# A change to a kernel

A Trainium2 kernel in Tile for eight cores. Each change is traced through the code before it is run; then its result is given, and at the end why.

## The inputs

From the reference program:

~~~python
kernel_name = 'mk_cond_resid_d2_seqx_r4_64bf8c'
~~~

The reference program's inputs, by name, type and shape, before any split over the cores:

~~~text
x: bfloat16 [16, 256, 512]
cond_2048: bfloat16 [16, 512]
L0_cond_W_emb: bfloat16 [512, 1024]
L0_cond_b_emb: bfloat16 [1024]
L0_cond_g_norm: bfloat16 [512]
L0_cond_W_qkv: bfloat16 [512, 1536]
L0_cond_g_q: bfloat16 [32]
L0_cond_g_k: bfloat16 [32]
L0_cond_W_out: bfloat16 [512, 512]
L1_cond_W_ih: bfloat16 [512, 1536]
L1_cond_W_hh: bfloat16 [512, 1536]
L1_cond_b_ih: bfloat16 [1536]
L1_cond_b_hh: bfloat16 [1536]
~~~

## The kernel

This version passes the check below.

~~~python
import concourse.bass as bass
import concourse.tile as tile
from concourse import mybir
AF = mybir.ActivationFunctionType
ALU = mybir.AluOpType
AX = mybir.AxisListType
BF = mybir.dt.bfloat16
F32 = mybir.dt.float32
ET = mybir.EngineType
T = 256
BLK = 64
BLOCKS = [(0, 32), (32, 32), (64, 64), (128, 64), (192, 64)]
OUTS = [(0, 64), (64, 64), (128, 64), (192, 48), (240, 16)]
PE_ORDER = [(1, 1), (1, 0), (1, 3), (0, 0), (0, 1), (3, 1), (0, 2), (2, 1), (3, 0), (3, 3), (2, 3), (2, 0), (0, 3), (3, 2), (1, 2), (2, 2)]
TWIN = (2, 3)
REP = 20
def input_shard_spec():
    b = ("core_a", "core_b", "hbm")
    return {"x": (b, None, None), "cond_2048": (b, None)}
def plan_scan(order, steps, tau=25.0):
    stream = [(t, k, m) for t in range(steps) for (k, m) in order]
    seen = []
    for k, m in order:
        if m not in seen:
            seen.append(m)
    loads = [(t, m) for t in range(steps) for m in seen]
    h_av = {(0, k): 0.0 for k in range(4)}
    free = {(t, m): 0.0 for m in range(4) for t in range(1 + (m in TWIN))}
    begun, count = set(), {}
    act_q, dve_q, plan = [(0.0, (0, 3, m), "cp", 0, m) for m in range(4)], [], []
    pe = act = dve = 0.0
    i = 0
    def soonest(q, at):
        return min((((max(x[0], at), x[1]), x) for x in q), default=None)
    while True:
        moved = False
        while i < len(stream):
            t, k, m = stream[i]
            if (t, k) not in h_av or ((t, m) not in begun and (t, m) not in free):
                break
            due = max(pe, h_av[(t, k)])
            for x in loads[:6]:
                if x == (t, m) or (x[0] <= t and x in free and max(pe, free[x]) + tau <= due + 3):
                    at = max(pe, free[x])
                    plan.append((at, "id", x[0], x[1], 0))
                    begun.add(x)
                    pe = at + tau
            loads = [x for x in loads[:8] if x not in begun] + loads[8:]
            at = max(pe, h_av[(t, k)])
            plan.append((at, "mm", t, m, k))
            pe = at + 3 * tau
            count[(t, m)] = count.get((t, m), 0) + 1
            if count[(t, m)] == 4:
                act_q.append((at + 2 * tau + 199, (t, 1, m), "sig", t, m))
            i += 1
            moved = True
        ca, cd = soonest(act_q, act), soonest(dve_q, dve)
        if ca is None and cd is None:
            if not moved:
                break
            continue
        if cd is None or (ca is not None and ca[0][0] <= cd[0][0]):
            at, x = ca[0][0], ca[1]
            act_q.remove(x)
            op, t, m = x[2:]
            plan.append((at, op, t, m, 0))
            act = at + DUR[op]
            if op == "sig":
                dve_q.append((at + 206, (t, 1, m), "s1", t, m))
            elif op == "tanh":
                dve_q.append((at + 206, (t, 0, m), "s2", t, m))
                free[(t + 1 + (m in TWIN), m)] = at + 216
        else:
            at, x = cd[0][0], cd[1]
            dve_q.remove(x)
            op, t, m = x[2:]
            plan.append((at, op, t, m, 0))
            dve = at + DUR[op]
            if op == "s1":
                act_q.append((at + 196, (t, 0, m), "tanh", t, m))
            else:
                h_av[(t + 1, m)] = at + 210
                if t + 1 < steps:
                    act_q.append((at + 200, (t + 1, 3, m), "cp", t + 1, m))
    return sorted(plan, key=lambda x: x[0])
DUR = {"id": 25.0, "mm": 75.0, "sig": 54, "tanh": 53, "cp": 95, "s1": 61, "s2": 61}
ENG = {"id": "PE", "mm": "PE", "sig": "ACT", "tanh": "ACT", "cp": "ACT", "s1": "DVE", "s2": "DVE"}
def fill_gaps(plan, chains):
    busy = {e: [] for e in ("PE", "ACT", "DVE")}
    for at, op, t, m, k in plan:
        busy[ENG[op]].append((at, at + DUR[op]))
    gaps = {}
    for e, iv in busy.items():
        g = [[b[0], c[0]] for b, c in zip([(0, iv[0][0])] + iv, iv) if False]
        for p, q in zip(iv, iv[1:]):
            if q[0] - p[1] > 20:
                g.append([p[1], q[0]])
        g.append([iv[-1][1], 1e12])
        gaps[e] = g
    ptr = {e: 0 for e in gaps}
    placed = []
    turn = 0
    for start, items in chains:
        end = []
        if items[0][0] == "PE":
            start = max(start, turn)
        for eng, dur, deps, emit in items:
            ready = max([start] + [end[i] + lat for i, lat in deps])
            if eng == "FREE":
                end.append(ready + dur)
                placed.append((ready, emit))
                continue
            i = ptr[eng]
            while True:
                lo, hi = gaps[eng][i]
                at = max(lo, ready)
                if at + dur <= hi:
                    break
                i += 1
            ptr[eng] = i
            gaps[eng][i][0] = at + dur
            placed.append((at, emit))
            end.append(at + dur)
        if items[0][0] == "PE":
            turn = max(end) + 250
    return placed
def kernel(tc, ins, outs):
    nc = tc.nc
    out = outs[0]
    V, S, P, G = nc.vector, nc.scalar, nc.tensor, nc.gpsimd
    def mm(o, l, r, start, stop, **kw):
        P.matmul(o, l, r, start=start, stop=stop, skip_group_check=True, **kw)
    with tc.sbuf_pool(name="keep", bufs=1) as kp:
        xt = kp.tile([128, 4, 512], BF, name="xt")
        nc.sync.dma_start(out=xt[:], in_=ins["x"].rearrange("b (h p) d -> p (b h) d", p=128))
        S.preload_act_table_set("natural_log_exp_and_others")
        ident = kp.tile([128, 128], BF, name="ident")
        rows = kp.tile([48, 128], BF, name="rows")
        G.memset(rows[:], 0.0)
        G.memset(ident[:], 0.0)
        G.affine_select(out=ident[:], in_=ident[:], compare_op=ALU.not_equal, fill=1.0, base=0,
                        pattern=[[-1, 128]], channel_multiplier=1)
        whh = kp.tile([128, 4, 12, 128], BF, name="whh")
        wih = kp.tile([128, 4, 12, 128], BF, name="wih")
        wout = kp.tile([128, 4, 512], BF, name="wout")
        x1 = kp.tile([128, 4, T, 2], BF, name="x1")
        gi = kp.tile([128, T, 4, 10], BF, name="gi")
        hist = kp.tile([128, T, 4, 6], BF, name="hist")
        h0 = kp.tile([128, 4, 2], BF, name="h0")
        vec = kp.tile([128, 48], F32, name="vec")
        bsum = kp.tile([128, 12], F32, name="bsum")
        oT = kp.tile([128, 4, 512], BF, name="oT")
        with tc.sbuf_pool(name="pro", bufs=1) as pr, tc.sbuf_pool(name="work", bufs=3) as wk, \
                tc.psum_pool(name="bkp", bufs=4) as bp, tc.psum_pool(name="scp", bufs=2) as sp:
            def bank(name, dt=F32, cols=512, rows=128):
                return bp.tile([rows, cols], dt, name=name, tag="bk")
            wemb = pr.tile([128, 4, 1024], BF, name="wemb")
            nc.scalar.dma_start(out=wemb[:], in_=ins["L0_cond_W_emb"].rearrange("(k p) c -> p k c", p=128))
            nc.sync.dma_start(out=rows[36:44, :], in_=ins["cond_2048"].rearrange("b (g p) -> (b g) p", p=128))
            nc.sync.dma_start(out=rows[24:32, :], in_=ins["L0_cond_b_emb"].rearrange("(g p) -> g p", p=128))
            nc.sync.dma_start(out=rows[32:36, :], in_=ins["L0_cond_g_norm"].rearrange("(g p) -> g p", p=128))
            nc.scalar.dma_start(out=rows[44:45, :].rearrange("a (r d) -> a r d", r=4),
                        in_=ins["L0_cond_g_q"].rearrange("(a r d) -> a r d", a=1, r=1).to_broadcast([1, 4, 32]))
            nc.scalar.dma_start(out=rows[45:46, :].rearrange("a (r d) -> a r d", r=4),
                        in_=ins["L0_cond_g_k"].rearrange("(a r d) -> a r d", a=1, r=1).to_broadcast([1, 4, 32]))
            nc.scalar.dma_start(out=rows[0:12, :], in_=ins["L1_cond_b_ih"].rearrange("(g p) -> g p", p=128))
            nc.scalar.dma_start(out=rows[12:24, :], in_=ins["L1_cond_b_hh"].rearrange("(g p) -> g p", p=128))
            wqkv = pr.tile([128, 4, 1536], BF, name="wqkv")
            for j in range(3):
                nc.sync.dma_start(out=wqkv[:, :, 512 * j:512 * j + 512],
                                  in_=ins["L0_cond_W_qkv"][:, 512 * j:512 * j + 512].rearrange("(k p) c -> p k c", p=128))
            nc.sync.dma_start(out=wout[:], in_=ins["L0_cond_W_out"].rearrange("(k p) c -> p k c", p=128))
            nc.sync.dma_start(out=wih[:], in_=ins["L1_cond_W_ih"].rearrange("(k p) (g c) -> p k g c", p=128, g=12))
            nc.sync.dma_start(out=whh[:], in_=ins["L1_cond_W_hh"].rearrange("(k p) (g c) -> p k g c", p=128, g=12))
            blk = pr.tile([128, 8, 32], BF, name="blk")
            G.memset(blk[:], 1.0 / 32)
            G.affine_select(out=blk[:], in_=blk[:], compare_op=ALU.is_ge, fill=0.0, base=0,
                            pattern=[[128, 8], [-32, 32]], channel_multiplier=1)
            G.affine_select(out=blk[:], in_=blk[:], compare_op=ALU.is_ge, fill=0.0, base=31,
                            pattern=[[-128, 8], [32, 32]], channel_multiplier=-1)
            spread = pr.tile([32, 8, 4, 32], BF, name="spread")
            G.memset(spread[:], 0.0)
            G.affine_select(out=spread[:], in_=spread[:], compare_op=ALU.not_equal, fill=1.0, base=0,
                            pattern=[[-4, 8], [-1, 4], [0, 32]], channel_multiplier=1)
            sel = pr.tile([128, 128], BF, name="sel")
            G.memset(sel[:], 0.0)
            for g in range(4):
                G.memset(sel[32 * g:32 * g + 1, :], 1.0)
            ones = pr.tile([128, 32], BF, name="ones")
            G.memset(ones[:], 1.0)
            mts = []
            for i in range(3):
                mt = pr.tile([128, 2, 128], BF, name=f"mt{i}")
                G.memset(mt[:], 0.0)
                mts.append(mt)
            tv = bank("tv", BF, 128)
            P.transpose(tv[:, 0:48], rows[:], ident[0:48, 0:48])
            V.tensor_copy(vec[:], tv[:, 0:48])
            condT = pr.tile([128, 4, 2], BF, name="condT")
            V.tensor_copy(condT[:], vec[:, 36:44].rearrange("p (b k) -> p k b", b=2))
            ss = pr.tile([128, 4], F32, name="ss")
            junk = pr.tile([128, 512], BF, name="junk")
            for i in range(4):
                S.activation(junk[:], xt[:, i, :], AF.Square, accum_out=ss[:, i:i + 1])
            rs = pr.tile([128, 4], F32, name="rs")
            V.tensor_scalar(rs[:], ss[:], 1.0 / 512, 1e-6, ALU.mult, ALU.add)
            S.activation(rs[:], rs[:], AF.Ln)
            S.activation(rs[:], rs[:], AF.Exp, scale=-0.5)
            xs = pr.tile([128, 4, 512], BF, name="xs")
            for i in range(4):
                V.tensor_scalar(xs[:, i, :], xt[:, i, :], rs[:, i:i + 1], None, ALU.mult)
            em = bank("em", F32, 16)
            for c in range(8):
                for k in range(4):
                    mm(em[:, 2 * c:2 * c + 2], wemb[:, k, 128 * c:128 * c + 128], condT[:, k, :], c == 0 and k == 0, k == 3)
            e1 = pr.tile([128, 8, 2], F32, name="e1")
            V.tensor_tensor(e1[:], em[:].rearrange("p (c b) -> p c b", b=2), vec[:, 24:32].unsqueeze(2).to_broadcast([128, 8, 2]), ALU.add)
            aa = pr.tile([128, 4, 2], F32, name="aa")
            V.scalar_tensor_tensor(aa[:], e1[:, 0:4, :], 1.0, vec[:, 32:36].unsqueeze(2).to_broadcast([128, 4, 2]), ALU.add, ALU.mult)
            xn = pr.tile([128, 4, 512], BF, name="xn")
            for k in range(4):
                xp = bank("xp", BF)
                for i in range(4):
                    P.transpose(xp[:, 128 * i:128 * i + 128], xs[:, i, 128 * k:128 * k + 128], ident[:])
                V.tensor_scalar(xn[:, k, 0:256], xp[:, 0:256], aa[:, k, 0:1], e1[:, 4 + k, 0:1], ALU.mult, ALU.add)
                S.activation(xn[:, k, 256:512], xp[:, 256:512], AF.Identity, bias=e1[:, 4 + k, 1:2], scale=aa[:, k, 1:2])
            gq = pr.tile([128, 2], F32, name="gq")
            V.tensor_scalar(gq[:, 0:1], vec[:, 44:45], 32.0 ** -0.5, None, ALU.mult)
            V.tensor_copy(gq[:, 1:2], vec[:, 45:46])
            V.tensor_copy(h0[:], condT[:])
            V.tensor_tensor(bsum[:, 0:8], vec[:, 0:8], vec[:, 12:20], ALU.add)
            V.tensor_scalar(bsum[:, 4:8], bsum[:, 4:8], -1.0, None, ALU.mult)
            V.tensor_copy(bsum[:, 8:12], vec[:, 8:12])
            G.memset(gi[:, :, :, 4:10:3], 0.0)
            for m in range(4):
                G.tensor_copy(gi[:, :, m, 5:9:3], vec[:, 20 + m:21 + m].unsqueeze(1).to_broadcast([128, T, 2]))
            for k in range(4):
                G.tensor_scalar(wih[:, k, 4:8, :], wih[:, k, 4:8, :], -1.0, None, ALU.mult)
            for k in range(4):
                G.tensor_scalar(whh[:, k, 4:8, :], whh[:, k, 4:8, :], -1.0, None, ALU.mult)
            qraw = pr.tile([128, 8, 512], BF, name="qraw")
            sq = pr.tile([128, 8, 512], BF, name="sq")
            qk = pr.tile([128, 8, 512], BF, name="qk")
            vt = pr.tile([128, 4, 512], BF, name="vt")
            def project(c):
                pq = bank("pq")
                for k in range(4):
                    mm(pq[:], wqkv[:, k, 128 * c:128 * c + 128], xn[:, k, :], k == 0, k == 3)
                V.tensor_copy(qraw[:, c, :], pq[:])
                S.activation(sq[:, c, :], pq[:], AF.Square)
            def values(i):
                pv = bank("pv")
                for k in range(4):
                    mm(pv[:], xn[:, k, 128 * i:128 * i + 128], wqkv[:, k, 1024:1536], k == 0, k == 3)
                S.activation(vt[:, i, :], pv[:], AF.Copy)
            def norms(cs):
                nrm = bank("nrm", F32, 512, 32)
                for n, c in enumerate(cs):
                    mm(nrm[:], blk[:, c, :], sq[:, c, :], n == 0, n == len(cs) - 1)
                rq = wk.tile([32, 512], F32, name="rq")
                rqb = wk.tile([32, 512], BF, name="rqb")
                V.tensor_scalar(rq[:], nrm[:], 1e-6, None, ALU.add)
                S.activation(rq[:], rq[:], AF.Ln)
                S.activation(rqb[:], rq[:], AF.Exp, scale=-0.5)
                return rqb
            def normed(c, rqb):
                pb = bank("pb")
                mm(pb[:], spread[:, c].rearrange("p a b -> p (a b)"), rqb[:], True, True)
                V.scalar_tensor_tensor(qk[:, c, :], qraw[:, c, :], gq[:, c // 4:c // 4 + 1], pb[:], ALU.mult, ALU.mult)
            def scores(u):
                b, c = u
                mt = mts[(4 * b + c) % 3]
                t0 = b * 256
                for pair in range(2):
                    sc = sp.tile([128, 2, 2, 256], F32, name="sc", tag="sc")
                    for j in range(2):
                        for gg in range(2):
                            g = 2 * pair + gg
                            r = slice(32 * g, 32 * g + 32)
                            mm(sc[:, gg, j, :], qk[r, c, t0 + 128 * j:t0 + 128 * j + 128], qk[r, 4 + c, t0:t0 + 256], True, True,
                               tile_position=(32 * g, 0))
                    V.tensor_reduce(mt[:, :, 64 * pair:64 * pair + 33:32], sc[:].rearrange("p g j k -> p j g k"), AX.X, ALU.max)
                return mt
            def attend(u, mt):
                b, c = u
                t0 = b * 256
                mtp = bank("mtp", BF, 256)
                for j in range(2):
                    P.transpose(mtp[:, 128 * j:128 * j + 128], mt[:, j, :], ident[:])
                nm = wk.tile([128, 256], BF, name="nm")
                S.activation(nm[:], mtp[:], AF.Copy, scale=-1.0)
                sts = [bank("st") for _ in range(4)]
                for kt in range(2):
                    for g in range(4):
                        r = slice(32 * g, 32 * g + 32)
                        mm(sts[g][:, 256 * kt:256 * kt + 256], qk[r, 4 + c, t0 + 128 * kt:t0 + 128 * kt + 128], qk[r, c, t0:t0 + 256],
                           kt == 0, False, tile_position=(32 * g, 0))
                    for g in range(4):
                        r = slice(32 * g, 32 * g + 32)
                        mm(sts[g][:, 256 * kt:256 * kt + 256], sel[r, :], nm[r, :], False, True, tile_position=(32 * g, 0))
                pes = []
                for g in range(4):
                    pe = wk.tile([128, 2, 256], BF, name="pe", tag=f"pe{g}")
                    S.activation(pe[:].rearrange("p a b -> p (a b)"), sts[g][:], AF.Exp)
                    pes.append(pe)
                return pes
            def combine(u, pes):
                b, c = u
                t0 = b * 256
                op = bank("op")
                for kt in range(2):
                    for g in range(4):
                        h = slice(128 * c + 32 * g, 128 * c + 32 * g + 32)
                        mm(op[32 * g:32 * g + 32, 0:256], vt[:, 2 * b + kt, h], pes[g][:, kt, :], kt == 0, False,
                           tile_position=(0, 32 * g))
                for kt in range(2):
                    for g in range(4):
                        mm(op[32 * g:32 * g + 32, 256:512], ones[:], pes[g][:, kt, :], False, kt == 1,
                           tile_position=(0, 32 * g))
                den = wk.tile([128, 256], F32, name="den")
                S.activation(den[:], op[:, 256:512], AF.Ln)
                S.activation(den[:], den[:], AF.Exp, scale=-1.0)
                V.tensor_tensor(oT[:, c, t0:t0 + 256], op[:, 0:256], den[:], ALU.mult)
            for c in (0, 4, 1, 5):
                project(c)
            ra = norms((0, 4, 1, 5))
            for c in (2, 6, 3, 7):
                project(c)
            for c in (0, 4, 1, 5):
                normed(c, ra)
            rz = norms((2, 6, 3, 7))
            units = [(0, 0), (1, 0), (0, 1), (1, 1), (0, 2), (1, 2), (0, 3), (1, 3)]
            mq = {}
            mq[0] = scores(units[0])
            for i in range(4):
                values(i)
            for c in (2, 6, 3, 7):
                normed(c, rz)
            pend = None
            for n, u in enumerate(units):
                if n + 1 < 8:
                    mq[n + 1] = scores(units[n + 1])
                pes = attend(u, mq[n])
                if pend:
                    combine(*pend)
                pend = (u, pes)
            combine(*pend)
        with tc.sbuf_pool(name="rec", bufs=1) as rp, tc.sbuf_pool(name="ow", bufs=2) as ow, \
                tc.psum_pool(name="rps", bufs=1) as rps, tc.psum_pool(name="tps", bufs=1) as tps, \
                tc.psum_pool(name="gps", bufs=1) as gps:
            warm = rp.tile([128, 1], F32, name="warm")
            rb = [rp.tile([128, 12], F32, name=f"rb{m}") for m in range(4)]
            dd = [rp.tile([128, 6], F32, name=f"dd{m}") for m in range(4)]
            ps = [[rps.tile([128, 512], F32, name=f"ps{m}_{i}") for i in range(1 + (m in TWIN))] for m in range(4)]
            def hcol(t, k):
                return h0[:, k, :] if t == 0 else hist[:, t - 1, k, 2::3]
            cnt = {}
            def emit(op, t, m, k):
                p, r = ps[m][t % len(ps[m])], rb[m]
                if op == "id":
                    mm(p[:, 0:10], ident[:], gi[:, t, m, :], True, False)
                elif op == "mm":
                    c = cnt[(t, m)] = cnt.get((t, m), 0) + 1
                    wide = p[:, 0:16 * REP].rearrange("p (r e) -> p r e", e=16)
                    for g, o in ((0, slice(0, 2)), (1, slice(2, 4)), (2, slice(5, 9, 3))):
                        if c == 4 and g == 2:
                            mm(p[:, o], whh[:, k, 4 * g + m, :], hcol(t, k), False, True)
                        else:
                            mm(wide[:, :, o], whh[:, k, 4 * g + m, :], hcol(t, k).unsqueeze(1).to_broadcast([128, REP, 2]), False, c == 4)
                elif op == "sig":
                    S.activation(r[:, 2:12:3], p[:, 0:4], AF.Sigmoid)
                elif op == "s1":
                    V.tensor_tensor_scan(p[:, 10:16], r[:, 0:6], p[:, 4:10], 0.0, ALU.mult, ALU.add)
                elif op == "cp":
                    S.activation(dd[m][:].rearrange("p (b e) -> p b e", b=2)[:, :, 0:3:2],
                                 hcol(t, m).unsqueeze(2).to_broadcast([128, 2, 2]), AF.Copy)
                elif op == "tanh":
                    S.activation(dd[m][:, 1:6:3], p[:, 12:16:3], AF.Tanh)
                else:
                    V.tensor_tensor_scan(hist[:, t, m, :], r[:, 6:12], dd[m][:], 0.0, ALU.mult, ALU.add)
            def gates_chain(t0, nt):
                items = []
                hold = {}
                half, off = t0 // 128, t0 % 128
                def add(eng, dur, deps, fn):
                    items.append((eng, dur, deps, fn))
                    return len(items) - 1
                def xmm(m, kind, i):
                    def fn():
                        if m == 0 and kind == "x" and i == 0:
                            hold["px"] = gps.tile([128, 4, 2, nt], F32, name="px", tag="gp")
                        px = hold["px"]
                        if kind == "x":
                            mm(px[:, m, i, :], xt[:, 2 * i + half, 128 * m:128 * m + 128], ident[:, off:off + nt], m == 0 and i == 0, False)
                        elif kind == "w":
                            mm(px[:, m], wout[:, i, 128 * m:128 * m + 128],
                               oT[:, i, :].rearrange("p (b t) -> p b t", b=2)[:, :, t0:t0 + nt], False, False)
                        else:
                            mm(px[:, m], ident[:], oT[:, m, :].rearrange("p (b t) -> p b t", b=2)[:, :, t0:t0 + nt], False, True)
                    return fn
                def xev(m):
                    def fn():
                        V.tensor_copy(x1[:, m, t0:t0 + nt, :].rearrange("p t b -> p b t"), hold["px"][:, m])
                    return fn
                def gmm(m, g, k):
                    def fn():
                        if g == 0 and k == 0:
                            hold[m] = gps.tile([128, 3, 2 * nt], F32, name="pg", tag="gp")
                        mm(hold[m][:, g], wih[:, k, 4 * g + m, :], x1[:, k, t0:t0 + nt].rearrange("p t b -> p (t b)"), g == 0 and k == 0, k == 3)
                    return fn
                def gev(m, g):
                    def fn():
                        o = gi[:, t0:t0 + nt, m, 2 * g:2 * g + 2] if g < 2 else gi[:, t0:t0 + nt, m, 6:10:3]
                        src = hold[m][:, g].rearrange("p (t b) -> p t b", b=2)
                        bias = bsum[:, 4 * g + m:4 * g + m + 1]
                        V.tensor_scalar(o, src, bias, None, ALU.add)
                    return fn
                wide = 2 * nt / 1.2
                last = None
                ev = []
                for m in range(4):
                    for i in range(2):
                        last = add("PE", max(wide / 2, 27), [], xmm(m, "x", i))
                    for i in range(4):
                        last = add("PE", max(wide, 27), [], xmm(m, "w", i))
                    last = add("PE", max(wide, 27), [], xmm(m, "o", 0))
                for m in range(4):
                    ev.append(add("DVE", 80 + 2 * nt / 0.96, [(last, 240)], xev(m)))
                done = []
                for m in range(4):
                    for g in range(3):
                        for k in range(4):
                            li = add("PE", max(wide, 27), [(ev[3], 250)] + [(d, 250) for ds in done for d in ds], gmm(m, g, k))
                    ds = []
                    for g in range(3):
                        ds.append(add("DVE", 80 + 2 * nt / 0.96, [(li, 240)], gev(m, g)))
                    done.append(ds)
                return items
            def out_chain(t0, nt):
                items = []
                hold = {}
                def adds(m):
                    def fn():
                        if m == 0:
                            hold["ot"] = ow.tile([128, 4, 2, nt], BF, name="ot", tag="ot")
                        G.tensor_tensor(hold["ot"][:, m], x1[:, m, t0:t0 + nt, :].rearrange("p t b -> p b t"),
                                        hist[:, t0:t0 + nt, m, 2::3].rearrange("p t b -> p b t"), ALU.add)
                    return fn
                def flip(m):
                    def fn():
                        if m == 0:
                            hold["tp"] = tps.tile([128, 512], BF, name="tp", tag="tp")
                        P.transpose(hold["tp"][0:2 * nt, 128 * m:128 * m + 128], hold["ot"][:, m].rearrange("p b t -> p (b t)"), ident[:])
                    return fn
                def evac(j):
                    def fn():
                        if j == 0:
                            hold["mine"] = ow.tile([128, 512], BF, name="mine", tag="mine")
                        V.tensor_copy(hold["mine"][0:2 * nt, 256 * j:256 * j + 256], hold["tp"][0:2 * nt, 256 * j:256 * j + 256])
                    return fn
                def send():
                    every = ow.tile([128, 8, 512], BF, name="every", tag="every")
                    mine = hold["mine"]
                    n = 2 * nt
                    with tc.collective(replica_groups=[list(range(8))], shared_outs=[every[:]], sems=1) as cc:
                        (recv,) = cc.sems
                        cc.remote_dma_broadcast_einops(every[0:n], mine[0:n], remote_sem=recv, repeat="R p f -> S p R f")
                        cc.wait_inc(recv, 16, acquire=[every[:]])
                    dst = out.rearrange("(r b) t d -> b t r d", b=2)
                    for b in range(2):
                        nc.sync.dma_start(out=dst[b, t0:t0 + nt], in_=every[nt * b:nt * b + nt])
                a = []
                for m in range(4):
                    items.append(("FREE", 300 + 4 * nt, [(m - 1, 0)] if m else [], adds(m)))
                for m in range(4):
                    items.append(("PE", 110, [(m, 100)], flip(m)))
                for j in range(2):
                    items.append(("DVE", 345, [(7, 240)], evac(j)))
                items.append(("FREE", 0, [(9, 200)], send))
                return items
            plan = plan_scan(PE_ORDER, T)
            when = {}
            for at, op, t, m, k in plan:
                if op == "s2":
                    when[t] = max(when.get(t, 0), at)
            chains = []
            for t0, nt in BLOCKS[1:]:
                chains.append((0 if t0 <= 64 else when[t0 - 128 + 2], gates_chain(t0, nt)))
            for t0, nt in OUTS:
                chains.append((when[t0 + nt - 1] + 300, out_chain(t0, nt)))
            chains.sort(key=lambda c: c[0])
            side = fill_gaps(plan, chains)
            todo = [(p[0], 0, n, ("op",) + tuple(p[1:])) for n, p in enumerate(plan)]
            todo += [(at, 1, n, fn) for n, (at, fn) in enumerate(side)]
            todo.sort(key=lambda x: x[:3])
            with tc.manual_schedule(engines={ET.PE, ET.Activation, ET.DVE}):
                S.activation(warm[:], oT[:, 3, 511:512], AF.Sigmoid)
                for m in range(4):
                    V.memset(rb[m][:], 0.0)
                    V.memset(rb[m][:, 7:12:3], -1.0)
                for _, _, _, fn in gates_chain(*BLOCKS[0]):
                    fn()
                for _, _, _, x in todo:
                    if isinstance(x, tuple):
                        emit(*x[1:])
                    else:
                        x()
~~~

## The check

Each version is built for the chip and then run in the instruction-level simulator with its race detector on. The run must end, and the outputs must be finite and agree with the reference within bounds. A version can fail by a data race, a semaphore race, a deadlock, NaN or inf, wrong values, a read of memory that it has not written, or a refusal by the build. The simulator fills memory that was never written with NaN and refuses most reads of bytes that still belong to an earlier tile. Tile gives a tile its slot at its first write; tiles of one tag take their slots in the order in which the code first writes them, while other ready work may be reordered; a deadlock over slots is found when the kernel is built.

## Change 1, to the kernel above

~~~diff
--- before.py
+++ after.py
@@ -11,47 +11,58 @@
 BLK = 64
 BLOCKS = [(0, 32), (32, 32), (64, 64), (128, 64), (192, 64)]
 OUTS = [(0, 64), (64, 64), (128, 64), (192, 48), (240, 16)]
-PE_ORDER = [(1, 1), (1, 0), (1, 3), (0, 0), (0, 1), (3, 1), (0, 2), (2, 1), (3, 0), (3, 3), (2, 3), (2, 0), (0, 3), (3, 2), (1, 2), (2, 2)]
-TWIN = (2, 3)
-REP = 20
+PE_ORDER = [("z", 0, 0), ("n", 0, 0), ("r", 0, 0), ("r", 1, 0), ("r", 0, 1), ("n", 0, 1),
+            ("r", 1, 1), ("z", 0, 1), ("n", 1, 0), ("n", 1, 1), ("z", 1, 1), ("z", 1, 0)]
+REP = 16
+DUR = {"id": 25.0, "mm": 100.0, "r": 57, "z": 57, "tanh": 56, "cp": 104, "s1": 64, "s2": 68}
+ENG = {"id": "PE", "mm": "PE", "r": "ACT", "z": "ACT", "tanh": "ACT", "cp": "ACT", "s1": "DVE", "s2": "DVE"}
 def input_shard_spec():
     b = ("core_a", "core_b", "hbm")
     return {"x": (b, None, None), "cond_2048": (b, None)}
-def plan_scan(order, steps, tau=25.0):
-    stream = [(t, k, m) for t in range(steps) for (k, m) in order]
+def plan_scan(order, steps):
+    stream = [(t,) + b for t in range(steps) for b in order]
     seen = []
-    for k, m in order:
-        if m not in seen:
-            seen.append(m)
-    loads = [(t, m) for t in range(steps) for m in seen]
-    h_av = {(0, k): 0.0 for k in range(4)}
-    free = {(t, m): 0.0 for m in range(4) for t in range(1 + (m in TWIN))}
-    begun, count = set(), {}
-    act_q, dve_q, plan = [(0.0, (0, 3, m), "cp", 0, m) for m in range(4)], [], []
+    for g, G, K in order:
+        if (g, G) not in seen:
+            seen.append((g, G))
+    loads = [(t,) + b for t in range(steps) for b in seen]
+    h_av = {(0, 0): 0.0, (0, 1): 0.0}
+    free = {(0,) + b: 0.0 for b in seen}
+    begun, count, met = set(), {}, {}
+    act_q, dve_q, plan = [(0.0, 9, "cp", 0, G) for G in range(2)], [], []
     pe = act = dve = 0.0
     i = 0
     def soonest(q, at):
-        return min((((max(x[0], at), x[1]), x) for x in q), default=None)
+        return min((((max(x[0], at), x[3], x[1]), x) for x in q), default=None)
+    def meet(op, t, G, at, prio):
+        k = (op, t, G)
+        if k in met:
+            dve_q.append((max(at, met[k]), prio, op, t, G))
+        met[k] = at
     while True:
         moved = False
         while i < len(stream):
-            t, k, m = stream[i]
-            if (t, k) not in h_av or ((t, m) not in begun and (t, m) not in free):
+            t, g, G, K = stream[i]
+            x0 = (t, g, G)
+            if (t, K) not in h_av or (x0 not in begun and x0 not in free):
                 break
-            due = max(pe, h_av[(t, k)])
-            for x in loads[:6]:
-                if x == (t, m) or (x[0] <= t and x in free and max(pe, free[x]) + tau <= due + 3):
+            due = max(pe, h_av[(t, K)])
+            for x in loads[:8]:
+                if x == x0 or (x[0] <= t and x in free and max(pe, free[x]) + 25 <= due + 3):
                     at = max(pe, free[x])
-                    plan.append((at, "id", x[0], x[1], 0))
+                    plan.append((at, "id") + x + (0,))
                     begun.add(x)
-                    pe = at + tau
-            loads = [x for x in loads[:8] if x not in begun] + loads[8:]
-            at = max(pe, h_av[(t, k)])
-            plan.append((at, "mm", t, m, k))
-            pe = at + 3 * tau
-            count[(t, m)] = count.get((t, m), 0) + 1
-            if count[(t, m)] == 4:
-                act_q.append((at + 2 * tau + 199, (t, 1, m), "sig", t, m))
+                    pe = at + 25
+            loads = [x for x in loads[:12] if x not in begun] + loads[12:]
+            at = max(pe, h_av[(t, K)])
+            plan.append((at, "mm") + x0 + (K,))
+            pe = at + 100
+            count[x0] = count.get(x0, 0) + 1
+            if count[x0] == 2:
+                if g == "n":
+                    meet("s1", t, G, at + 75 + 215, 1)
+                else:
+                    act_q.append((at + 75 + 199, 1 if g == "r" else 2, g, t, G))
             i += 1
             moved = True
         ca, cd = soonest(act_q, act), soonest(dve_q, dve)
@@ -62,32 +73,34 @@
         if cd is None or (ca is not None and ca[0][0] <= cd[0][0]):
             at, x = ca[0][0], ca[1]
             act_q.remove(x)
-            op, t, m = x[2:]
-            plan.append((at, op, t, m, 0))
+            op, t, G = x[2:]
+            plan.append((at, op, t, "", G, 0))
             act = at + DUR[op]
-            if op == "sig":
-                dve_q.append((at + 206, (t, 1, m), "s1", t, m))
+            if op == "r":
+                meet("s1", t, G, at + 210, 1)
+                free[(t + 1, "r", G)] = at + 220
+            elif op == "z":
+                meet("s2", t, G, at + 210, 0)
+                free[(t + 1, "z", G)] = at + 220
             elif op == "tanh":
-                dve_q.append((at + 206, (t, 0, m), "s2", t, m))
-                free[(t + 1 + (m in TWIN), m)] = at + 216
+                meet("s2", t, G, at + 210, 0)
+                free[(t + 1, "n", G)] = at + 220
         else:
             at, x = cd[0][0], cd[1]
             dve_q.remove(x)
-            op, t, m = x[2:]
-            plan.append((at, op, t, m, 0))
+            op, t, G = x[2:]
+            plan.append((at, op, t, "", G, 0))
             dve = at + DUR[op]
             if op == "s1":
-                act_q.append((at + 196, (t, 0, m), "tanh", t, m))
+                act_q.append((at + 204, 0, "tanh", t, G))
             else:
-                h_av[(t + 1, m)] = at + 210
+                h_av[(t + 1, G)] = at + 217
                 if t + 1 < steps:
-                    act_q.append((at + 200, (t + 1, 3, m), "cp", t + 1, m))
+                    act_q.append((at + 205, 9, "cp", t + 1, G))
     return sorted(plan, key=lambda x: x[0])
-DUR = {"id": 25.0, "mm": 75.0, "sig": 54, "tanh": 53, "cp": 95, "s1": 61, "s2": 61}
-ENG = {"id": "PE", "mm": "PE", "sig": "ACT", "tanh": "ACT", "cp": "ACT", "s1": "DVE", "s2": "DVE"}
 def fill_gaps(plan, chains):
     busy = {e: [] for e in ("PE", "ACT", "DVE")}
-    for at, op, t, m, k in plan:
+    for at, op, t, g, G, K in plan:
         busy[ENG[op]].append((at, at + DUR[op]))
     gaps = {}
     for e, iv in busy.items():
@@ -127,7 +140,7 @@
 def kernel(tc, ins, outs):
     nc = tc.nc
     out = outs[0]
-    V, S, P, G = nc.vector, nc.scalar, nc.tensor, nc.gpsimd
+    V, S, P, Q = nc.vector, nc.scalar, nc.tensor, nc.gpsimd
     def mm(o, l, r, start, stop, **kw):
         P.matmul(o, l, r, start=start, stop=stop, skip_group_check=True, **kw)
     with tc.sbuf_pool(name="keep", bufs=1) as kp:
@@ -136,16 +149,16 @@
         S.preload_act_table_set("natural_log_exp_and_others")
         ident = kp.tile([128, 128], BF, name="ident")
         rows = kp.tile([48, 128], BF, name="rows")
-        G.memset(rows[:], 0.0)
-        G.memset(ident[:], 0.0)
-        G.affine_select(out=ident[:], in_=ident[:], compare_op=ALU.not_equal, fill=1.0, base=0,
+        Q.memset(rows[:], 0.0)
+        Q.memset(ident[:], 0.0)
+        Q.affine_select(out=ident[:], in_=ident[:], compare_op=ALU.not_equal, fill=1.0, base=0,
                         pattern=[[-1, 128]], channel_multiplier=1)
         whh = kp.tile([128, 4, 12, 128], BF, name="whh")
         wih = kp.tile([128, 4, 12, 128], BF, name="wih")
         wout = kp.tile([128, 4, 512], BF, name="wout")
         x1 = kp.tile([128, 4, T, 2], BF, name="x1")
-        gi = kp.tile([128, T, 4, 10], BF, name="gi")
-        hist = kp.tile([128, T, 4, 6], BF, name="hist")
+        gi = kp.tile([128, T, 32], BF, name="gi")
+        hist = kp.tile([128, T, 24], BF, name="hist")
         h0 = kp.tile([128, 4, 2], BF, name="h0")
         vec = kp.tile([128, 48], F32, name="vec")
         bsum = kp.tile([128, 12], F32, name="bsum")
@@ -173,25 +186,25 @@
             nc.sync.dma_start(out=wih[:], in_=ins["L1_cond_W_ih"].rearrange("(k p) (g c) -> p k g c", p=128, g=12))
             nc.sync.dma_start(out=whh[:], in_=ins["L1_cond_W_hh"].rearrange("(k p) (g c) -> p k g c", p=128, g=12))
             blk = pr.tile([128, 8, 32], BF, name="blk")
-            G.memset(blk[:], 1.0 / 32)
-            G.affine_select(out=blk[:], in_=blk[:], compare_op=ALU.is_ge, fill=0.0, base=0,
+            Q.memset(blk[:], 1.0 / 32)
+            Q.affine_select(out=blk[:], in_=blk[:], compare_op=ALU.is_ge, fill=0.0, base=0,
                             pattern=[[128, 8], [-32, 32]], channel_multiplier=1)
-            G.affine_select(out=blk[:], in_=blk[:], compare_op=ALU.is_ge, fill=0.0, base=31,
+            Q.affine_select(out=blk[:], in_=blk[:], compare_op=ALU.is_ge, fill=0.0, base=31,
                             pattern=[[-128, 8], [32, 32]], channel_multiplier=-1)
             spread = pr.tile([32, 8, 4, 32], BF, name="spread")
-            G.memset(spread[:], 0.0)
-            G.affine_select(out=spread[:], in_=spread[:], compare_op=ALU.not_equal, fill=1.0, base=0,
+            Q.memset(spread[:], 0.0)
+            Q.affine_select(out=spread[:], in_=spread[:], compare_op=ALU.not_equal, fill=1.0, base=0,
                             pattern=[[-4, 8], [-1, 4], [0, 32]], channel_multiplier=1)
             sel = pr.tile([128, 128], BF, name="sel")
-            G.memset(sel[:], 0.0)
+            Q.memset(sel[:], 0.0)
             for g in range(4):
-                G.memset(sel[32 * g:32 * g + 1, :], 1.0)
+                Q.memset(sel[32 * g:32 * g + 1, :], 1.0)
             ones = pr.tile([128, 32], BF, name="ones")
-            G.memset(ones[:], 1.0)
+            Q.memset(ones[:], 1.0)
             mts = []
             for i in range(3):
                 mt = pr.tile([128, 2, 128], BF, name=f"mt{i}")
-                G.memset(mt[:], 0.0)
+                Q.memset(mt[:], 0.0)
                 mts.append(mt)
             tv = bank("tv", BF, 128)
             P.transpose(tv[:, 0:48], rows[:], ident[0:48, 0:48])
@@ -231,13 +244,12 @@
             V.tensor_tensor(bsum[:, 0:8], vec[:, 0:8], vec[:, 12:20], ALU.add)
             V.tensor_scalar(bsum[:, 4:8], bsum[:, 4:8], -1.0, None, ALU.mult)
             V.tensor_copy(bsum[:, 8:12], vec[:, 8:12])
-            G.memset(gi[:, :, :, 4:10:3], 0.0)
             for m in range(4):
-                G.tensor_copy(gi[:, :, m, 5:9:3], vec[:, 20 + m:21 + m].unsqueeze(1).to_broadcast([128, T, 2]))
+                Q.tensor_copy(gi[:, :, 16 + 4 * m:20 + 4 * m:2], vec[:, 20 + m:21 + m].unsqueeze(1).to_broadcast([128, T, 2]))
             for k in range(4):
-                G.tensor_scalar(wih[:, k, 4:8, :], wih[:, k, 4:8, :], -1.0, None, ALU.mult)
+                Q.tensor_scalar(wih[:, k, 4:8, :], wih[:, k, 4:8, :], -1.0, None, ALU.mult)
             for k in range(4):
-                G.tensor_scalar(whh[:, k, 4:8, :], whh[:, k, 4:8, :], -1.0, None, ALU.mult)
+                Q.tensor_scalar(whh[:, k, 4:8, :], whh[:, k, 4:8, :], -1.0, None, ALU.mult)
             qraw = pr.tile([128, 8, 512], BF, name="qraw")
             sq = pr.tile([128, 8, 512], BF, name="sq")
             qk = pr.tile([128, 8, 512], BF, name="qk")
@@ -349,35 +361,46 @@
                 tc.psum_pool(name="rps", bufs=1) as rps, tc.psum_pool(name="tps", bufs=1) as tps, \
                 tc.psum_pool(name="gps", bufs=1) as gps:
             warm = rp.tile([128, 1], F32, name="warm")
-            rb = [rp.tile([128, 12], F32, name=f"rb{m}") for m in range(4)]
-            dd = [rp.tile([128, 6], F32, name=f"dd{m}") for m in range(4)]
-            ps = [[rps.tile([128, 512], F32, name=f"ps{m}_{i}") for i in range(1 + (m in TWIN))] for m in range(4)]
+            ra = [rp.tile([128, 8], F32, name=f"ra{G}") for G in range(2)]
+            rz = [rp.tile([128, 12], F32, name=f"rz{G}") for G in range(2)]
+            dd = [rp.tile([128, 12], F32, name=f"dd{G}") for G in range(2)]
+            ps = {(g, G): rps.tile([128, 512], F32, name=f"ps{g}{G}") for g in "rzn" for G in range(2)}
+            slot = {("r", 0): (0, 4), ("r", 1): (4, 4), ("z", 0): (8, 4), ("z", 1): (12, 4), ("n", 0): (16, 8), ("n", 1): (24, 8)}
             def hcol(t, k):
-                return h0[:, k, :] if t == 0 else hist[:, t - 1, k, 2::3]
-            cnt = {}
-            def emit(op, t, m, k):
-                p, r = ps[m][t % len(ps[m])], rb[m]
+                return h0[:, k, :] if t == 0 else hist[:, t - 1, 6 * k + 2:6 * k + 6:3]
+            seen = set()
+            def emit(op, t, g, G, K):
                 if op == "id":
-                    mm(p[:, 0:10], ident[:], gi[:, t, m, :], True, False)
+                    o, n = slot[(g, G)]
+                    mm(ps[(g, G)][:, 0:n], ident[:], gi[:, t, o:o + n], True, False)
                 elif op == "mm":
-                    c = cnt[(t, m)] = cnt.get((t, m), 0) + 1
+                    last = (t, g, G) in seen
+                    seen.add((t, g, G))
+                    p = ps[(g, G)]
                     wide = p[:, 0:16 * REP].rearrange("p (r e) -> p r e", e=16)
-                    for g, o in ((0, slice(0, 2)), (1, slice(2, 4)), (2, slice(5, 9, 3))):
-                        if c == 4 and g == 2:
-                            mm(p[:, o], whh[:, k, 4 * g + m, :], hcol(t, k), False, True)
-                        else:
-                            mm(wide[:, :, o], whh[:, k, 4 * g + m, :], hcol(t, k).unsqueeze(1).to_broadcast([128, REP, 2]), False, c == 4)
-                elif op == "sig":
-                    S.activation(r[:, 2:12:3], p[:, 0:4], AF.Sigmoid)
+                    for k in (2 * K, 2 * K + 1):
+                        for j in range(2):
+                            w = whh[:, k, 4 * "rzn".index(g) + 2 * G + j, :]
+                            o = slice(4 * j, 4 * j + 4, 2) if g == "n" else slice(2 * j, 2 * j + 2)
+                            if last and k % 2 and j:
+                                mm(p[:, o], w, hcol(t, k), False, True)
+                            else:
+                                mm(wide[:, :, o], w, hcol(t, k).unsqueeze(1).to_broadcast([128, REP, 2]), False, last and k % 2 == 1)
+                elif op == "r":
+                    S.activation(ra[G][:, 1:8:2], ps[("r", G)][:, 0:4], AF.Sigmoid)
+                elif op == "z":
+                    S.activation(rz[G][:, 2:12:3], ps[("z", G)][:, 0:4], AF.Sigmoid)
                 elif op == "s1":
-                    V.tensor_tensor_scan(p[:, 10:16], r[:, 0:6], p[:, 4:10], 0.0, ALU.mult, ALU.add)
+                    p = ps[("n", G)]
+                    V.tensor_tensor_scan(p[:, 8:16], ra[G][:], p[:, 0:8], 0.0, ALU.mult, ALU.add)
                 elif op == "cp":
-                    S.activation(dd[m][:].rearrange("p (b e) -> p b e", b=2)[:, :, 0:3:2],
-                                 hcol(t, m).unsqueeze(2).to_broadcast([128, 2, 2]), AF.Copy)
+                    h = h0[:].rearrange("p k b -> p (k b)")[:, 4 * G:4 * G + 4] if t == 0 else hist[:, t - 1, 12 * G + 2:12 * G + 12:3]
+                    S.activation(dd[G][:].rearrange("p (j e) -> p j e", e=3)[:, :, 0:3:2],
+                                 h.unsqueeze(2).to_broadcast([128, 4, 2]), AF.Copy)
                 elif op == "tanh":
-                    S.activation(dd[m][:, 1:6:3], p[:, 12:16:3], AF.Tanh)
+                    S.activation(dd[G][:, 1:12:3], ps[("n", G)][:, 9:16:2], AF.Tanh)
                 else:
-                    V.tensor_tensor_scan(hist[:, t, m, :], r[:, 6:12], dd[m][:], 0.0, ALU.mult, ALU.add)
+                    V.tensor_tensor_scan(hist[:, t, 12 * G:12 * G + 12], rz[G][:], dd[G][:], 0.0, ALU.mult, ALU.add)
             def gates_chain(t0, nt):
                 items = []
                 hold = {}
@@ -410,7 +433,7 @@
                     return fn
                 def gev(m, g):
                     def fn():
-                        o = gi[:, t0:t0 + nt, m, 2 * g:2 * g + 2] if g < 2 else gi[:, t0:t0 + nt, m, 6:10:3]
+                        o = gi[:, t0:t0 + nt, 8 * g + 2 * m:8 * g + 2 * m + 2] if g < 2 else gi[:, t0:t0 + nt, 17 + 4 * m:20 + 4 * m:2]
                         src = hold[m][:, g].rearrange("p (t b) -> p t b", b=2)
                         bias = bsum[:, 4 * g + m:4 * g + m + 1]
                         V.tensor_scalar(o, src, bias, None, ALU.add)
@@ -443,8 +466,8 @@
                     def fn():
                         if m == 0:
                             hold["ot"] = ow.tile([128, 4, 2, nt], BF, name="ot", tag="ot")
-                        G.tensor_tensor(hold["ot"][:, m], x1[:, m, t0:t0 + nt, :].rearrange("p t b -> p b t"),
-                                        hist[:, t0:t0 + nt, m, 2::3].rearrange("p t b -> p b t"), ALU.add)
+                        Q.tensor_tensor(hold["ot"][:, m], x1[:, m, t0:t0 + nt, :].rearrange("p t b -> p b t"),
+                                        hist[:, t0:t0 + nt, 6 * m + 2:6 * m + 6:3].rearrange("p t b -> p b t"), ALU.add)
                     return fn
                 def flip(m):
                     def fn():
@@ -480,7 +503,7 @@
                 return items
             plan = plan_scan(PE_ORDER, T)
             when = {}
-            for at, op, t, m, k in plan:
+            for at, op, t, g, G, K in plan:
                 if op == "s2":
                     when[t] = max(when.get(t, 0), at)
             chains = []
@@ -495,9 +518,10 @@
             todo.sort(key=lambda x: x[:3])
             with tc.manual_schedule(engines={ET.PE, ET.Activation, ET.DVE}):
                 S.activation(warm[:], oT[:, 3, 511:512], AF.Sigmoid)
-                for m in range(4):
-                    V.memset(rb[m][:], 0.0)
-                    V.memset(rb[m][:, 7:12:3], -1.0)
+                for i in range(2):
+                    V.memset(ra[i][:], 0.0)
+                    V.memset(rz[i][:], 0.0)
+                    V.memset(rz[i][:, 1:12:3], -1.0)
                 for _, _, _, fn in gates_chain(*BLOCKS[0]):
                     fn()
                 for _, _, _, x in todo:
~~~

### Trace

1. The diff, hunk by hunk.
- Header: `PE_ORDER` becomes 12 blocks (gate, output pair G, input pair K). `REP` goes 20 to 16, `TWIN` goes, and `DUR`/`ENG` move up with new keys.
- `plan_scan`: loads, `free`, `meet` and the queues are rekeyed by gate and pair.
- `fill_gaps`: 6-field plan entries.
- `nc.gpsimd` is renamed from `G` to `Q` throughout.
- `gi` becomes [128, T, 32], `hist` [128, T, 24]. The zero memset of `gi` goes, and the bias copy lands at 16+4m.
- Recurrence: `ra`, `rz`, `dd` per pair, six PSUM tiles in `ps`, and a new `emit`.
- `gev` and `adds` are re-indexed. The `when` loop unpacks six fields, and the memsets cover `ra` and `rz`.

2. Names. Does rebinding `ra`, `rz` or `G` break an earlier use? `normed(c, ra)` and `normed(c, rz)` run before the lists are made and take the value as an argument. Each former `G.` call reads `Q.`. Plan entries are `(at, "id") + x + (0,)`, `(at, "mm") + x0 + (K,)` or `(at, op, t, "", G, 0)`, six fields each, and `emit(*x[1:])` passes five. Closed.

3. Layout of `gi`. r occupies 0..7 and z 8..15 through `8 * g + 2 * m`. For n, the bias sits at 16+4m and 18+4m, the x part at 17+4m and 19+4m. For m=3 these are 28, 30 and 29, 31, so all 32 columns have a writer. The slots (0,4) to (24,8) match pairs m=0,1 and m=2,3.

4. The scans. `ra` holds 0 at even places (memset) and r at odd ones, so `s1` gives hn, then r·hn+xn, in p[8:16]. `tanh` reads 9, 11, 13, 15. `rz` repeats 0, -1, z' (1-z) against `dd` = h, n, h: h; n-h; (1-z)(n-h)+h. The result lands at 3i+2, which `hcol` reads at 6k+2 and 6k+5. The arithmetic holds.

5. PSUM. Six one-bank tiles plus `tps` and `gps` make eight banks. `id` with start=True clears the bank's bits, as the Trainium skill's PSUM page states. The wide products then add in r=0 and overwrite clear columns for r≥1, up to column 255. Columns 8..15 of the n bank are written only by `s1`. No overlap appears.

6. Can `id` overwrite a bank before its reader is emitted? `free[(t+1,"r",G)]` follows `r`, `"z"` follows `z`, and `"n"` follows `tanh`, each plus 220. `cp` for G=0 and G=1 runs near 1503 and 1890 of a step, well ahead of the `s2` that needs it. Closed.

7. The side work now needs time on PE. Question: does `fill_gaps` still place the gates of block (32,32) before `id` at t=32? Emission follows planned time, so a late `gev` is emitted after the `id` that needs it.

Step 0: ids are forced just before first use. PE ends at 1350, `s2(0)` is at 1398, h0 is ready at 1615, `s2(1)` is at 1785 and h1 is ready at 2002.

A later step, relative to h0 ready: z00 0, n00 100, r00 200, r10 300, r01 400, n01 500, r11 600, z01 700. Then the n1 id at 800, n10 825, n11 925, the z1 id at 1025, z11 1050, z10 1150, end 1250.

ACT and DVE: r0 at 400+274=674, s1(0) at 884, tanh0 at 1088, s2(0) at 1298, next h0 at 1515. n1 meets at 1215, tanh1 at 1419, z1 at 1475, s2(1) at 1685, h1 at 1902. That is 387 into the next step, before r01 at 400. The period is therefore 1515 and stays so.

8. PE gaps in each period. The loads are z0 at 1250..1275, n0 at 1308 (free 1088+220), then r0 and r1 up to 1383. The idle spans are 1275..1308 (33 ns) and 1383..1515 (132 ns). Total work is 1200 + 6·25 = 1350, and 1515 - 1350 = 165, which agrees.

9. Demand of block (32,32): `wide` = 64/1.2 = 53.3. There are 8 x items at 27, 16 w, 4 o and 48 `gmm`, so 68 items of 53.3. The 33 ns span takes none of these; the 132 ns span takes two. That is at least 34 steps, without the waits on `ev` and on each `done` (240, evacuations, 250). Only steps 0..31 precede `id` at t=32.

By group: the first 20 wide items take about ten to twelve steps, and each m then takes about six steps plus a wait. m=0 finishes near step 20, m=1 near 27, m=2 near 34 and m=3 near 41.

10. Does any looser reading rescue it? Blocks (32,32) and (64,64) together need about 3840 + 7680 = 11520 ns before step 64. Perfect packing gives at most 64·165 = 10560. The items of block (64,64) are 106.7 ns, one per step, so 68 of them cannot meet step 64 either. The unmodified schedule is a different case: its m=2 path (idx 15, then sig, s1, tanh, s2, and k=2 first used at idx 7) forces a period near 1667 or more, leaving well over 300 ns for these items.

11. Consequence at t=32. `id` for ("r",1) reads `gi[:, 32, 4:8]`, whose only writers are `gev(2,0)` and `gev(3,0)`, emitted later. Those columns never had another write; the removed memset covered none of the x parts. The tracker sees a read followed by a write, so it orders them in that direction: no race and no cycle. The never-written bytes hold NaN and pass through `ident` into PSUM, since 0·NaN poisons every partition, then through sigmoid, the scan and `hist`.

12. Remaining places. `adds` is emitted at chain start and may likewise read `x1` before a late `xev`. The last gap of 1e12 lets every item be placed, so planning ends.

13. Forecast: the algebra, banks and names hold, but the gaps on PE are too small for the gate blocks. The unwritten part of `gi` is consumed at step 32 on every schedule. The read is of never-written memory, filled with NaN, so it should show first as NaN, with a report of the read itself second.

Verdict before the run: it produces NaN or inf (chance of passing: 5 in 100).

### Result

The version read memory that it had not written, or went out of bounds.

~~~text
concourse.bass_interp.WorkerFailure: Worker process crashed during simulation: 1 (exit code 1), 2 (exit code 1), 3 (exit code 1), 4 (exit code 1), 5 (exit code 1), 6 (exit code 1), 7 (exit code 1), 8 (exit code 1)
Worker 1 raised RuntimeError: Attempt to read data for sbuf tensor gi_111 (id: 13) accessed memory that's partially uninitialized
(The other workers' errors are in this exception's `raised`, and on stderr.)
~~~

## Trying a fix

Steps 9 to 11 found it: the partially uninitialized read of `gi_111` is an `id` emitted before the late `gev` items of its block. Beyond block (32, 32), block (64, 64) misses its deadline too, so both must be emitted before the recurrence.

~~~diff
--- before.py
+++ after.py
@@ -508,5 +508,5 @@
                     when[t] = max(when.get(t, 0), at)
             chains = []
-            for t0, nt in BLOCKS[1:]:
+            for t0, nt in BLOCKS[3:]:
                 chains.append((0 if t0 <= 64 else when[t0 - 128 + 2], gates_chain(t0, nt)))
             for t0, nt in OUTS:
@@ -523,6 +523,7 @@
                     V.memset(rz[i][:], 0.0)
                     V.memset(rz[i][:, 1:12:3], -1.0)
-                for _, _, _, fn in gates_chain(*BLOCKS[0]):
-                    fn()
+                for b in BLOCKS[:3]:
+                    for _, _, _, fn in gates_chain(*b):
+                        fn()
                 for _, _, _, x in todo:
                     if isinstance(x, tuple):
~~~

`gi` is complete through step 127 before any `id`. Blocks (128, 64) and (192, 64) place one wide item per 132 ns gap, about 75 steps each: near steps 77 and 156, ahead of 128 and 192. Output flips then stay apart, so the single `tp` slot should not lock. The risks are a misjudged gap, or wrong values or a race in the recurrence, which the first fault may have hidden; neither looks likely. Chance of passing: 85 in 100.

The patched version passed the check.

The run confirms that the emission order was the fault: with blocks (32, 32) and (64, 64) emitted first, every `id` reads written bytes; nothing was run on a chip. It does not test the step counts. The patch cures the fault and gives up those two blocks' overlap. "both must be emitted before the recurrence" is too strong: any order that puts `gev` before its `id` would do. The last two blocks still rest on planned gaps.

## Why change 1 failed

Deciding rule, from the result: the simulator refuses an ordinary matmul's read of SBUF bytes that were never written. Side work is emitted by planned time, and nothing in `fill_gaps` holds it to the step that reads it. Before the change the longer period, by estimate 1667 ns or more for 1300 of PE work, left about 367 ns a step for it. The emission order alone shows that a chip would be harmed: PE would read whatever bytes stood in `gi`.

The trace in hindsight. The trace's forecast had the cause right but the kind of failure wrong. Steps 7 to 9 decided it: the gap arithmetic, recounted, gives 1515, 33, 132 and 68 items. Step 9's finish steps are too late: the waits on `ev` and `done` mostly end before the next 132 ns span, so the PE items of m=0 to 3 end near steps 17, 23, 29 and 35. Step 11 is therefore false in calling `gev(2,0)` late: by this recount only the writers of m=3 come after the `id` of t=32, which fits "partially uninitialized". Step 13 is false: "it should show first as NaN, with a report of the read itself second". The simulator refused the read of `gi` itself, so the passage of NaN through `ident` in step 11 did not happen either. That the refused read was `("r", 1)` at t=32 stays likely. Step 10's 1667 is an estimate, not run. Step 12's late `x1` read is not shown by the failing run; the patched version did not meet it.

To carry over. When a change shortens the period of a planned recurrence, or otherwise changes the idle time of its engines, recount whether the side work that fills its engine gaps is still emitted before the first read of what it writes; a late writer here is a refused read of unwritten memory.
